# A change to a kernel

A Trainium2 kernel in Tile for eight cores. Each change is traced through the code before it is run; then its result is given, and at the end why.

## The inputs

From the reference program:

~~~python
kernel_name = 'mk_pixart_seq_d1_seqx_r2_af0890'
~~~

The reference program's inputs, by name, type and shape, before any split over the cores:

~~~text
x: bfloat16 [16, 100, 512]
cond_1024: bfloat16 [16, 512]
ctx_1024: bfloat16 [16, 722, 512]
L0_xcond_W_mod: bfloat16 [512, 3072]
L0_xcond_b_mod: bfloat16 [3072]
L0_xcond_W_qkv: bfloat16 [512, 1536]
L0_xcond_b_qkv: bfloat16 [1536]
L0_xcond_W_proj: bfloat16 [512, 512]
L0_xcond_b_proj: bfloat16 [512]
L0_xcond_W_qc: bfloat16 [512, 512]
L0_xcond_b_qc: bfloat16 [512]
L0_xcond_W_kvc: bfloat16 [512, 1024]
L0_xcond_b_kvc: bfloat16 [1024]
L0_xcond_W_cproj: bfloat16 [512, 512]
L0_xcond_b_cproj: bfloat16 [512]
L0_xcond_W_mlp1: bfloat16 [512, 2048]
L0_xcond_b_mlp1: bfloat16 [2048]
L0_xcond_W_mlp2: bfloat16 [2048, 512]
L0_xcond_b_mlp2: bfloat16 [512]
~~~

## The kernel

This version passes the check below.

~~~python
from contextlib import ExitStack
import concourse.bass as bass
import concourse.tile as tile
from concourse import mybir
from concourse.masks import make_identity
BF = mybir.dt.bfloat16
F32 = mybir.dt.float32
AF = mybir.ActivationFunctionType
ALU = mybir.AluOpType
P = "L0_xcond_"
NB = 2
T = 100
S = 722
H = 512
C = 4
SCALE = 32.0 ** -0.5
KT = 122
NKT = 6
KROWS = [122, 122, 122, 122, 122, 112]
EPS = 1e-6
I32 = mybir.dt.int32
RSQRT_MAGIC = 0x5F3759DF
SUM_MAX = 2.0 ** 40
SYNC = mybir.DependencyInfo(mybir.DependencyClass.Sync, mybir.DependencyReason.DATA)
def input_shard_spec():
    m = ("core_a", "core_b", "hbm")
    return {
        "x": (m, None, None),
        P + "W_mod": (None, m),
        P + "b_mod": (m,),
        "ctx_1024": (m, None, None),
    }
ACT_T = [[True, True, True], [False, True, False]]
ACT_K = [[False, True] * 4, [False] * 8]
ACT_V = [[False] * 6, [False] * 6]
ORDER = """
cols1 x_T1 cols1 x_stat1 x_T1 x_T0 x_stat0 x_T0 ctx_T00 x_stat1 centre0 ctx_T00 x_stat0 ctx_stat00 x_rstd
centre0 ctx_stat00 mod1_4 fold0 ctx_T02 ctx_stat05 x_rstd x_apply0 centre0 ctx_T02 ctx_T04 centre0 centre0
centre0 x_mod0 x_apply1 ctx_T04 x_mod0 x_mod1 x_mod1 k001 ctx_stat05 ctx_stat04 ctx_stat03 k001 k010
ctx_stat04 ctx_stat03 ctx_stat02 ctx_stat02 mod1_16 ctx_stat01 self_q1 k010 ctx_stat01 ctx_rstd0 self_q1
self_q0 ctx_rstd0 ctx_rstd0 self_k0 self_q0 self_k0 self_v0 self_v0 self_scores0 self_scores0 cols2 fold0
cols2 self_scores0 fold0 self_v1 fold1 x2_base0 ctx_stat11 x_base0 x_base0 ctx_stat11 self_attn0 x_base1
self_v1 x_base1 self_attn0 self_k1 ctx_stat14 self_attn0 self_k1 k000 ctx_stat14 ctx_stat15 x2_base1
self_attn0 self_attn0 self_scores1 self_scores1 centre1 k000 ctx_stat15 self_scores1 ctx_stat13 k020
ctx_stat12 centre1 k020 centre1 self_attn1 k030 self_attn1 ctx_stat13 ctx_stat12 ctx_stat10 centre1 self_proj0
self_attn1 k030 k011 self_attn1 self_attn1 centre1 self_proj0 self_proj1 k011 self_proj0 ln20 centre1
ctx_stat10 ctx_rstd1 ctx_rstd1 ln20 self_proj1 ctx_rstd1 ln20 ln20 ln20 v00 ln20 ln20 ln20 ln20 k021 v00
cross_q0 k021 self_proj1 ln21 cross_q0 k031 cs00 k031 cs00 v01 cs00 v02 v01 cs03 ctx_T10 v02 cs03 cs03 v03
ctx_T10 ln21 v03 cs01 ln21 cs01 ln21 ln21 pv00 ctx_T12 ln21 cs01 v05 ctx_T12 pv01 v05 cs04 ln21 cs04 ctx_T14
v04 cs04 ctx_T14 k101 ln21 v04 k101 cs05 cs05 k100 ln21 cross_q1 cs05 k100 cross_q1 k110 cs02 k130 k110 cs02
cs02 k130 k120 k121 k120 cs11 k111 k121 cs11 cs11 v10 k111 cs10 v10 cs10 k131 cs10 v14 k131 cs15 v14 cs15 v12
cs15 v12 v11 cs13 pv02 v11 cs13 pv03 cs13 pv04 pv05 cross_norm0 cs12 cross_norm0 fold1 fold1 v13 cross_norm0
cross_norm0 x1_base0 cs12 cross_out0 cs12 v13 x1_base1 cross_out0 pv10 cs14 cs14 ln30 v15 cs14 ln30 v15 ln30
pv11 pv12 ln30 pv13 ln30 ln30 ln30 pv14 x2_base0 ln30 pv15 ln30 ln30 ln30 cross_norm1 ln30 ln30 mlp1_01
cross_norm1 cross_norm1 cross_norm1 cross_out1 mlp1_01 mlp1_01 mlp1_01 mlp1_01 cross_out1 ln31 mlp1_00 ln31
mlp1_00 ln31 ln31 mlp1_00 mlp1_00 mlp1_00 mlp1_02 mlp1_02 mlp1_02 ln31 mlp1_02 ln31 mlp1_02 ln31 mlp1_03 ln31
x2_base1 ln31 ln31 ln31 mlp1_10 mlp1_03 mlp1_03 mlp1_03 mlp1_03 mlp1_10 mlp1_11 mlp1_10 mlp1_10 mlp1_10 flag
flag flag OPEN GUARD mlp2_00 mlp1_11 mlp1_11 mlp1_11 mlp1_13 mlp1_11 mlp2_00 mlp1_12 mlp1_13 mlp1_13 mlp2_00
mlp1_13 mlp1_13 mlp1_12 mlp2_00 mlp1_12 mlp1_12 mlp1_12 mlp2_00 mlp2_10 mlp2_00 mlp2_10 mlp2_10 mlp2_10
mlp2_00 mlp2_10 mlp2_10 send10 mlp2_11 mlp2_00 mlp2_00 mlp2_00 send00 mlp2_11 mlp2_11 mlp2_11 mlp2_11 mlp2_11
send11
""".split()
class InOrder:
    def __init__(self, tc, eng):
        self._tc, self._eng = tc, eng
    def __getattr__(self, name):
        f = getattr(self._eng, name)
        def call(*a, **k):
            return self._tc.keep_in_program_order(f(*a, **k))
        return call
def kernel(tc, ins, outs):
    nc = tc.nc
    out = outs[0]
    with ExitStack() as st:
        W = st.enter_context(tc.tile_pool(name="w", bufs=1))
        sb = st.enter_context(tc.tile_pool(name="sb", bufs=2))
        ps_s = st.enter_context(tc.tile_pool(name="ps_s", bufs=2, space=bass.MemoryType.PSUM))
        ps_x = st.enter_context(tc.tile_pool(name="ps_x", bufs=2, space=bass.MemoryType.PSUM))
        ps_a = st.enter_context(tc.tile_pool(name="ps_a", bufs=1, space=bass.MemoryType.PSUM))
        body(nc, tc, ins, out, W, sb, ps_s, ps_x, ps_a)
def body(nc, tc, ins, out, W, sb, ps_s, ps_x, ps_a):
    PE, ACT, DVE, POOL, q = (InOrder(tc, e) for e in (nc.tensor, nc.scalar, nc.vector, nc.gpsimd, nc.sync))
    def wt(shape, name, dt=BF, tag=None):
        return W.tile(shape, dt, name=name, tag=tag or name)
    def st(shape, name, dt=BF, tag=None, bufs=None):
        kw = {"bufs": bufs} if bufs else {}
        return sb.tile(shape, dt, name=name, tag=tag or name, **kw)
    def xps(shape, name, dt=F32):
        return ps_x.tile(shape, dt, name=name, tag="x")
    def sps(shape, name, dt=F32):
        return ps_s.tile(shape, dt, name=name, tag="s")
    nc.scalar.preload_act_table_set("natural_log_exp_and_others")
    x_nat = wt([T, NB, H], "x_nat")
    w_mod = wt([128, C, 3 * 128], "w_mod")
    w_qkv = wt([128, C, 3 * H], "w_qkv")
    w_proj = wt([128, C, H], "w_proj")
    w_qc = wt([128, C, H], "w_qc")
    w_kvc = [wt([128, C, H], "w_kc"), wt([128, C, H], "w_vc")]
    w_cproj = wt([128, C, H], "w_cproj")
    w_1 = wt([128, C, 4 * H], "w_1")
    w_2 = wt([128, 4 * C, H], "w_2")
    ctx_nat = [wt([KT, NKT, H], f"ctx_nat{b}") for b in range(NB)]
    ident = wt([128, 128], "ident")
    rows = [wt([67, 128], "rows0"), wt([12, 128], "rows1"), wt([36, 128], "rows2")]
    rmap = {}
    fill = [0, 0, 0]
    def wsrc(n):
        return ins[P + n].rearrange("(k p) n -> p k n", p=128)
    def row_loads(i, eng, names):
        for n in names:
            src = ins["cond_1024"].rearrange("b (k d) -> (b k) d", d=128) if n == "c" else \
                ins[P + n].rearrange("(k d) -> k d", d=128)
            if n == "b_kvc":
                src = src[C:2 * C, :]
            k = src.shape[0]
            r = fill[i]
            eng.dma_start(out=rows[i][r:r + k, :], in_=src)
            rmap[n] = (i, r)
            fill[i] += k
    def ctx_load(b, part):
        src, dst = ins["ctx_1024"][b], ctx_nat[b]
        if part == 0:
            q.dma_start(out=dst[:, 0:2, :], in_=src[0:2 * KT, :].rearrange("(t p) d -> p t d", p=KT))
        else:
            q.dma_start(out=dst[:, 2:5, :], in_=src[2 * KT:5 * KT, :].rearrange("(t p) d -> p t d", p=KT))
            q.dma_start(out=dst[0:KROWS[5], 5, :], in_=src[5 * KT:S, :])
    make_identity(nc, ident[:])
    row_loads(0, q, ("c",))
    row_loads(0, ACT, ("b_mod",))
    row_loads(1, ACT, ("b_qkv",))
    q.dma_start(out=w_mod[:], in_=wsrc("W_mod"))
    ctx_load(0, 0)
    q.dma_start(out=x_nat[:], in_=ins["x"].rearrange("b t d -> t b d"))
    q.dma_start(out=w_kvc[0][:], in_=wsrc("W_kvc")[:, :, 0:H])
    ctx_load(0, 1)
    def late_loads(after):
        g = q.dma_start(out=w_qkv[:, :, 0:2 * H], in_=wsrc("W_qkv")[:, :, 0:2 * H])
        tc.add_manual_dep(g.ins, after.ins.name, SYNC, reason="exchange first")
        q.dma_start(out=w_qkv[:, :, 2 * H:3 * H], in_=wsrc("W_qkv")[:, :, 2 * H:3 * H])
        q.dma_start(out=w_proj[:], in_=wsrc("W_proj"))
        row_loads(2, q, ("b_proj", "b_qc", "b_cproj", "b_mlp1", "b_mlp2", "b_kvc"))
        q.dma_start(out=w_qc[:], in_=wsrc("W_qc"))
        q.dma_start(out=w_kvc[1][:], in_=wsrc("W_kvc")[:, :, H:2 * H])
        ctx_load(1, 0)
        ctx_load(1, 1)
        q.dma_start(out=w_cproj[:], in_=wsrc("W_cproj"))
        q.dma_start(out=w_1[:], in_=wsrc("W_mlp1"))
        q.dma_start(out=w_2[:], in_=wsrc("W_mlp2"))
    ones32 = wt([128, 32], "ones32")
    DVE.memset(ones32[:], 1.0)
    onesH = wt([128, 128], "onesH")
    DVE.memset(onesH[:], 1.0 / H)
    eps_t = wt([128, 1], "eps_t", F32)
    DVE.memset(eps_t[:], EPS)
    warm = wt([128, H], "warm")
    DVE.memset(warm[:], 0.0)
    def ps_a_tile(name, tag):
        return ps_a.tile([128, 512], F32, name=name, tag=tag)
    def pe_warm(n):
        ps = ps_a_tile("warm_ps", "acc")
        for _ in range(n):
            PE.matmul(ps[:], lhsT=onesH[:], rhs=warm[:], start=True, stop=True)
    colt = [None] * 3
    def to_cols(i):
        n = rows[i].shape[0]
        cp = xps([128, n], f"cols_ps{i}", BF)
        PE.transpose(cp[:], rows[i][:], ident[0:n, 0:n])
        colt[i] = wt([128, n], f"cols{i}", F32)
        DVE.tensor_copy(out=colt[i][:], in_=cp[:])
    def col(n, k=0, cnt=1):
        i, r = rmap[n]
        return colt[i][:, r + k:r + k + cnt]
    def bcast(v, n=T):
        return v.unsqueeze(2).to_broadcast([128, v.shape[1], n])
    def mm4(ps, w, c0, rhs):
        for k in range(C):
            PE.matmul(ps, lhsT=w[:, k, c0:c0 + 128], rhs=rhs(k), start=(k == 0), stop=(k == C - 1))
    def proj_one(w, c0, rhs, name):
        ps = xps([128, C, T], name)
        for m in range(C):
            mm4(ps[:, m, :], w, c0 + m * 128, lambda k: rhs[:, k, :])
        return ps
    def layernorm_T(dst, xb, name, newton=False):
        sq = st([128, C, T], name + "sq", tag="lnsq")
        DVE.tensor_tensor(out=sq[:], in0=xb, in1=xb, op=ALU.mult)
        yield
        ps = xps([128, 2, T], name + "ps")
        for i, s_ in enumerate((xb, sq)):
            for k in range(C):
                PE.matmul(ps[:, i, :], lhsT=onesH[:], rhs=s_[:, k, :], start=(k == 0), stop=(k == C - 1))
        yield
        msq = st([128, T], name + "msq", F32, tag="lnmsq")
        ACT.activation(out=msq[:], in_=ps[:, 0, :], func=AF.Square)
        yield
        m = st([128, T], name + "m", tag="lnm")
        DVE.tensor_copy(out=m[:], in_=ps[:, 0, :])
        yield
        rs = st([128, T], name + "rs", tag="lnrs")
        if newton:
            DVE.scalar_tensor_tensor(out=msq[:], in0=ps[:, 1, :], scalar=EPS, in1=msq[:], op0=ALU.add, op1=ALU.subtract)
            y = st([128, T], name + "y", F32, tag="nwy")
            t = st([128, T], name + "t", F32, tag="nwt")
            DVE.tensor_scalar(out=t[:].bitcast(I32), in0=msq[:].bitcast(I32), scalar1=1, scalar2=None,
                              op0=ALU.arith_shift_right)
            DVE.tensor_scalar(out=y[:].bitcast(I32), in0=t[:].bitcast(I32), scalar1=-1.0, scalar2=float(RSQRT_MAGIC),
                              op0=ALU.mult, op1=ALU.add)
            for i in range(2):
                DVE.tensor_tensor(out=t[:], in0=y[:], in1=y[:], op=ALU.mult)
                DVE.scalar_tensor_tensor(out=t[:], in0=t[:], scalar=-0.5, in1=msq[:], op0=ALU.mult, op1=ALU.mult)
                DVE.scalar_tensor_tensor(out=(rs if i else y)[:], in0=t[:], scalar=1.5, in1=y[:], op0=ALU.add,
                                         op1=ALU.mult)
            yield
        else:
            DVE.tensor_tensor(out=msq[:], in0=ps[:, 1, :], in1=msq[:], op=ALU.subtract)
            yield
            ACT.activation(out=msq[:], in_=msq[:], func=AF.Ln, bias=eps_t[:])
            yield
            ACT.activation(out=rs[:], in_=msq[:], func=AF.Exp, scale=-0.5)
            yield
        DVE.tensor_tensor(out=dst, in0=xb, in1=m[:].unsqueeze(1).to_broadcast([128, C, T]), op=ALU.subtract)
        yield
        DVE.tensor_tensor(out=dst, in0=dst, in1=rs[:].unsqueeze(1).to_broadcast([128, C, T]), op=ALU.mult)
    def score_mm(dst, q_, k, k0, rows_, g, j):
        PE.matmul(dst, lhsT=k[32 * j:32 * j + 32, g, k0:k0 + rows_], rhs=q_[32 * j:32 * j + 32, g],
                  start=True, stop=True)
    def sum_mm(sm, p, rows_, first, last):
        for j in range(4):
            PE.matmul(sm[32 * j:32 * j + 32, 0:C * T], lhsT=ones32[0:rows_, :], rhs=p[0:rows_, j, :],
                      start=first, stop=last, skip_group_check=True, tile_position=(0, 32 * j))
    def pv_mm(acc, p, v, rows_, first, last):
        for g in range(C):
            for j in range(4):
                h = 4 * g + j
                PE.matmul(acc[32 * j:32 * j + 32, g * T:(g + 1) * T],
                          lhsT=v[0:rows_, h * 32:(h + 1) * 32], rhs=p[0:rows_, j, g * T:(g + 1) * T],
                          start=(first and g == 0), stop=last, skip_group_check=True,
                          tile_position=(0, 32 * j))
    def pv_norm(acc, sm, dst, name, n):
        rc = st([128, C * T], name + "rc", F32, tag="rc")
        ACT.activation(out=rc[:], in_=sm[:, 0:C * T], func=AF.Ln)
        yield
        ACT.activation(out=rc[:], in_=rc[:], func=AF.Exp, scale=-1.0)
        yield
        DVE.tensor_tensor(out=dst, in0=acc[:, 0:C * T].rearrange("p (c t) -> p c t", c=C),
                          in1=rc[:].rearrange("p (c t) -> p c t", c=C), op=ALU.mult)
        yield
        j = st([128, C * T], name + "j", tag="junk")
        DVE.scalar_tensor_tensor(out=j[:], in0=sm[:, 0:C * T], scalar=1.0, in1=rc[:], op0=ALU.mult, op1=ALU.add,
                                 accum_out=chk[:, n:n + 1])
    pe_warm(6)
    to_cols(0)
    sil = wt([128, 64], "sil", F32)
    ACT.activation(out=sil[:], in_=col("c", 0, 64), func=AF.Exp, scale=-1.0)
    DVE.tensor_scalar(out=sil[:], in0=sil[:], scalar1=1.0, scalar2=None, op0=ALU.add)
    DVE.reciprocal(out=sil[:], in_=sil[:])
    silb = wt([128, 16, C], "silb")
    DVE.tensor_tensor(out=silb[:].rearrange("p b k -> p (b k)"), in0=sil[:], in1=col("c", 0, 64), op=ALU.mult)
    pe_warm(4)
    mod_ps = xps([128, 3, 16], "mod_ps")
    for m in range(3):
        for k in range(C):
            PE.matmul(mod_ps[:, m, :], lhsT=w_mod[:, k, m * 128:(m + 1) * 128], rhs=silb[:, :, k],
                      start=(k == 0), stop=(k == C - 1))
    mod_s = wt([128, 8, 3, NB], "mod_s", F32)
    for m in range(3):
        mod_done = DVE.tensor_scalar(
            out=mod_s[:, :, m, :], in0=mod_ps[:, m, :].rearrange("p (s b) -> p s b", b=NB),
            scalar1=col("b_mod", m), scalar2=None, op0=ALU.add)
    late_loads(mod_done)
    modT = wt([128, 24, NB], "modT", F32)
    mod_v = modT[:].rearrange("p (r m) b -> p r (m b)", r=8)
    with tc.collective(replica_groups=[list(range(8))], shared_outs=[mod_v], sems=1) as cc:
        (recv,) = cc.sems
        inc = cc.remote_dma_broadcast_einops(mod_v, mod_s[:].rearrange("p s m b -> p s (m b)"), remote_sem=recv,
                                             rearrange="R p S f -> S p R f")
        cc.wait_inc(recv, inc, acquire=[mod_v])
    def per_b(shape, name, dt=BF, tag=None):
        return [wt(shape, f"{name}{b}", dt, f"{tag}{b}" if tag else None) for b in range(NB)]
    xn = per_b([T, H], "xn")
    xm = per_b([128, C, T], "xm")
    qT = per_b([128, C, T], "qT")
    kT = per_b([128, C, T], "kT")
    vS = per_b([T, H], "vS")
    pS = per_b([T, 4, C * T], "pS")
    xT = per_b([128, C, T], "xT")
    xbase = per_b([128, C, T], "xbase")
    x1 = per_b([128, C, T], "x1_")
    xq = per_b([128, C, T], "xq")
    qcT = per_b([128, C, T], "qcT")
    ctxT = per_b([128, C, S], "ctxT")
    KcT = per_b([128, C, S], "KcT")
    Vc = per_b([KT, NKT, H], "Vc")
    x2 = per_b([128, C, T], "x2_")
    x2g = per_b([128, C, T], "x2g_")
    chk = wt([128, 2 * NB], "chk", F32)
    okj = wt([128, 2 * NB], "okj")
    okn = wt([128, 1], "okn")
    flag = wt([1, 1], "flag", I32)
    xm2 = per_b([128, C, T], "xm2_")
    hT = per_b([128, 16, T], "hT", tag="ctx_nat")
    rsC = per_b([128, NKT], "rsC", F32)
    rsS = per_b([128, NKT], "rsS", F32)
    mvC = per_b([128, NKT, 2], "mvC", F32)
    mvX = wt([128, NB, 2], "mvX", F32)
    rsX = wt([128, NB], "rsX", F32)
    oS, oC, xl = per_b([128, C, T], "oS"), per_b([128, C, T], "oC"), per_b([128, C, T], "xl")
    bias_p = [wt([128, C], "bias_p0", F32), wt([128, C], "bias_p1", F32)]
    x3 = per_b([128, C, T], "x3_")
    PIECES = [1, 2]
    on = [[wt([T, H // PIECES[b]], f"on{b}{i}") for i in range(PIECES[b])] for b in range(NB)]
    accs, acss = [None] * NB, [None] * NB
    pC = [[None] * NKT for _ in range(NB)]
    POOL.memset(mvC[0][:], 1.0)
    POOL.memset(mvC[1][:], 1.0)
    def to_cols_u(i):
        n = rows[i].shape[0]
        cp = xps([128, n], f"cols_ps{i}", BF)
        PE.transpose(cp[:], rows[i][:], ident[0:n, 0:n])
        yield
        DVE.tensor_copy(out=colt[i][:], in_=cp[:])
    def row_stats(mv, src):
        bs = st([128, 6], "bs", F32, bufs=6)
        DVE.bn_stats(out=bs[0:src.shape[0], :], in_=src)
        yield
        DVE.bn_aggr(out=mv[0:src.shape[0], :], in_=bs[0:src.shape[0], :])
    def x_stat(b):
        return row_stats(mvX[:, b, :], x_nat[:, b, :])
    def x_rstd():
        ACT.activation(out=rsX[0:T, :], in_=mvX[0:T, :, 1], func=AF.Ln, bias=eps_t[0:T, :])
        yield
        ACT.activation(out=rsX[0:T, :], in_=rsX[0:T, :], func=AF.Exp, scale=-0.5)
    def x_apply(b):
        DVE.tensor_scalar(out=xn[b][:], in0=x_nat[:, b, :], scalar1=mvX[0:T, b, 0:1], scalar2=rsX[0:T, b:b + 1],
                          op0=ALU.subtract, op1=ALU.mult)
        yield
    def mod_one(s0):
        DVE.tensor_scalar(out=modT[:, s0:s0 + 4, :], in0=modT[:, s0:s0 + 4, :], scalar1=1.0,
                          scalar2=None, op0=ALU.add)
        yield
    def transposed(src, name):
        xp = xps([128, C, T], name, BF)
        for k in range(C):
            PE.transpose(xp[:, k, :], src[:, k * 128:(k + 1) * 128], ident[0:T, 0:T])
        return xp
    def x_T(b):
        xp = transposed(x_nat[:, b, :], f"x_ps{b}")
        yield
        ACT.copy(out=xT[b][:], in_=xp[:])
    def x_mod(b):
        xp = transposed(xn[b], f"xn_ps{b}")
        yield
        for k in range(C):
            if b == 0:
                DVE.tensor_scalar(out=xm[b][:, k, :], in0=xp[:, k, :], scalar1=modT[:, 4 + k, b:b + 1],
                                  scalar2=modT[:, k, b:b + 1], op0=ALU.mult, op1=ALU.add)
            else:
                ACT.activation(out=xm[b][:, k, :], in_=xp[:, k, :], func=AF.Identity,
                               scale=modT[:, 4 + k, b:b + 1], bias=modT[:, k, b:b + 1])
    def self_q(b):
        ps = proj_one(w_qkv, 0, xm[b], f"q_ps{b}")
        yield
        DVE.tensor_tensor(out=qT[b][:], in0=ps[:], in1=bcast(col("b_qkv", 0, 4)), op=ALU.add)
    def self_k(b):
        ps = proj_one(w_qkv, H, xm[b], f"k_ps{b}")
        yield
        ACT.copy(out=kT[b][:], in_=ps[:])
    def self_v(b):
        ps = xps([128, H], f"v_ps{b}")
        for k in range(C):
            PE.matmul(ps[0:T, :], lhsT=xm[b][:, k, :], rhs=w_qkv[:, k, 2 * H:3 * H],
                      start=(k == 0), stop=(k == C - 1))
        yield
        DVE.tensor_copy(out=vS[b][:], in_=ps[0:T, :])
    def scores(dst, name, q_, k_, k0, r, scale):
        pss = [sps([128, 2, 512], f"{name}_{pr}") for pr in range(2)]
        for g in range(C):
            for j in range(4):
                score_mm(pss[j // 2][0:r, j % 2, g * T:(g + 1) * T], q_, k_, k0, r, g, j)
        for pr in range(2):
            yield
            ACT.activation(out=dst[0:r, 2 * pr:2 * pr + 2, :], in_=pss[pr][0:r, :, 0:C * T], func=AF.Exp, scale=scale)
    def self_scores(b):
        return scores(pS[b], f"ss{b}", qT[b], kT[b], 0, T, SCALE)
    def acc_pair(name):
        return (ps_a_tile(f"acc_{name}", "acc"), ps_a_tile(f"sm_{name}", "sm"))
    def self_attn(b):
        acc, sm = acc_pair(f"s{b}")
        sum_mm(sm, pS[b], T, True, True)
        pv_mm(acc, pS[b], vS[b], T, True, True)
        yield
        yield from pv_norm(acc, sm, oS[b][:], f"so{b}", b)
    def fold_bias(i, w, bv, bo):
        r = st([128, C], f"bvr{i}", tag="bvr")
        DVE.tensor_copy(out=r[:], in_=bv())
        yield
        ps = xps([128, C], f"bf_ps{i}")
        for m in range(C):
            mm4(ps[:, m:m + 1], w, m * 128, lambda k: r[:, k:k + 1])
        yield
        DVE.tensor_tensor(out=bias_p[i][:], in0=ps[:], in1=bo(), op=ALU.add)
    def x_base(b):
        gb = st([128, C], f"gb{b}", F32, tag="gb")
        POOL.tensor_tensor(out=gb[:], in0=modT[:, 8:12, b], in1=bias_p[0][:], op=ALU.mult)
        yield
        POOL.tensor_tensor(out=xbase[b][:], in0=xT[b][:], in1=bcast(gb[:]), op=ALU.add)
    def self_proj(b):
        ps = proj_one(w_proj, 0, oS[b], f"pr_ps{b}")
        yield
        g = st([128, C, T], f"xg{b}", tag="xg")
        DVE.tensor_tensor(out=g[:], in0=ps[:], in1=bcast(modT[:, 8:12, b]), op=ALU.mult)
        yield
        DVE.tensor_tensor(out=xq[b][:], in0=g[:], in1=xbase[b][:], op=ALU.add)
    def x1_base(b):
        POOL.tensor_tensor(out=x1[b][:], in0=xq[b][:], in1=bcast(bias_p[1][:]), op=ALU.add)
        yield
    def ln2(b):
        return layernorm_T(xl[b][:], xq[b][:], f"ln2_{b}")
    def cross_q(b):
        ps = proj_one(w_qc, 0, xl[b], f"qc_ps{b}")
        yield
        DVE.tensor_tensor(out=qcT[b][:], in0=ps[:], in1=bcast(col("b_qc", 0, 4)), op=ALU.add)
    def centre(i, engs):
        ps = xps([128, H], f"wm_ps{i}")
        for k in range(C):
            PE.matmul(ps[:], lhsT=onesH[:], rhs=w_kvc[i][:, k, :], start=(k == 0), stop=(k == C - 1))
        yield
        wm = st([128, H], f"wm{i}", tag="wm")
        ACT.copy(out=wm[:], in_=ps[:])
        for k, eng in enumerate(engs):
            yield
            eng.tensor_tensor(out=w_kvc[i][:, k, :], in0=w_kvc[i][:, k, :], in1=wm[:], op=ALU.subtract)
    def ctx_T(b, t2, act=True):
        n = KROWS[t2] + KROWS[t2 + 1]
        ps = xps([128, C, 2 * KT], f"cxT{b}{t2}", BF)
        for t in (t2, t2 + 1):
            r, o = KROWS[t], (t - t2) * KT
            for k in range(C):
                PE.transpose(ps[:, k, o:o + r], ctx_nat[b][0:r, t, k * 128:(k + 1) * 128], ident[0:r, 0:r])
        yield
        dst = ctxT[b][:, :, t2 * KT:t2 * KT + n]
        if act:
            ACT.copy(out=dst, in_=ps[:, :, 0:n])
        else:
            DVE.tensor_copy(out=dst, in_=ps[:, :, 0:n])
    def ctx_stat(b, t):
        return row_stats(mvC[b][:, t, :], ctx_nat[b][0:KROWS[t], t, :])
    def ctx_rstd(b):
        ACT.activation(out=rsC[b][0:KT, :], in_=mvC[b][0:KT, :, 1], func=AF.Ln, bias=eps_t[0:KT, :])
        yield
        ACT.activation(out=rsC[b][0:KT, :], in_=rsC[b][0:KT, :], func=AF.Exp, scale=-0.5)
        yield
        POOL.tensor_scalar(out=rsS[b][0:KT, :], in0=rsC[b][0:KT, :], scalar1=SCALE, scalar2=None, op0=ALU.mult)
    def k_proj(b, m, hf, act):
        ps = xps([128, 361], f"kc{b}{m}{hf}")
        mm4(ps[:], w_kvc[0], m * 128, lambda k: ctxT[b][:, k, hf * 361:(hf + 1) * 361])
        yield
        dst = KcT[b][:, m, hf * 361:(hf + 1) * 361]
        if act:
            ACT.copy(out=dst, in_=ps[:])
        else:
            DVE.tensor_copy(out=dst, in_=ps[:])
    def v_proj(b, t, act):
        r = KROWS[t]
        ps = xps([128, 512], f"vc{b}{t}")
        for k in range(C):
            PE.matmul(ps[0:r, :], lhsT=ctxT[b][:, k, t * KT:t * KT + r], rhs=w_kvc[1][:, k, :],
                      start=(k == 0), stop=(k == C - 1))
        yield
        if act:
            ACT.activation(out=Vc[b][0:r, t, :], in_=ps[0:r, :], func=AF.Copy, scale=rsC[b][0:r, t:t + 1])
        else:
            DVE.tensor_scalar(out=Vc[b][0:r, t, :], in0=ps[0:r, :], scalar1=rsC[b][0:r, t:t + 1], scalar2=None,
                              op0=ALU.mult)
    def cross_scores(b, t):
        pC[b][t] = st([KT, 4, C * T], f"pc{b}{t}", tag="p_cross", bufs=9)
        r = KROWS[t]
        yield from scores(pC[b][t], f"cs{b}{t}", qcT[b], KcT[b], t * KT, r, rsS[b][0:r, t:t + 1])
    def cross_pv(b, t):
        if t == 0:
            accs[b] = acc_pair(f"c{b}")
        acc, sm = accs[b]
        sum_mm(sm, pC[b][t], KROWS[t], t == 0, t == NKT - 1)
        pv_mm(acc, pC[b][t], Vc[b][:, t], KROWS[t], t == 0, t == NKT - 1)
        yield
    def flag_up():
        DVE.tensor_scalar(out=okj[:], in0=chk[:], scalar1=SUM_MAX, scalar2=None, op0=ALU.is_le, op1=ALU.add,
                          accum_out=okn[:])
        yield
        ps = xps([1, 1], "ok_ps")
        PE.matmul(ps[:], lhsT=okn[:], rhs=ones32[:, 0:1], start=True, stop=True)
        yield
        DVE.tensor_scalar(out=flag[:], in0=ps[:], scalar1=128.0 * 2 * NB - 0.5, scalar2=None, op0=ALU.is_lt)
    def cross_norm(b):
        yield from pv_norm(*accs[b], oC[b][:], f"co{b}", NB + b)
    def cross_out(b):
        ps = proj_one(w_cproj, 0, oC[b], f"cp_ps{b}")
        yield
        DVE.tensor_tensor(out=x2[b][:], in0=ps[:], in1=x1[b][:], op=ALU.add)
    def ln3(b):
        yield from layernorm_T(xm2[b][:], x2[b][:], f"ln3_{b}", newton=b == 1)
        for k in range(C):
            yield
            DVE.tensor_scalar(out=xm2[b][:, k, :], in0=xm2[b][:, k, :], scalar1=modT[:, 16 + k, b:b + 1],
                              scalar2=modT[:, 12 + k, b:b + 1], op0=ALU.mult, op1=ALU.add)
    def x2_base(b):
        gm = st([128, C], f"gbm{b}", F32, tag="gbm")
        POOL.tensor_tensor(out=gm[:], in0=modT[:, 20:24, b], in1=col("b_mlp2", 0, 4), op=ALU.mult)
        yield
        POOL.tensor_tensor(out=x2g[b][:], in0=x2[b][:], in1=bcast(gm[:]), op=ALU.add)
    def mlp1(b, i):
        ps = xps([128, C, T], f"m1_{b}{i}")
        for m in range(C):
            mm4(ps[:, m, :], w_1, (i * C + m) * 128, lambda k: xm2[b][:, k, :])
        for m in range(C):
            yield
            c = i * C + m
            ACT.activation(out=hT[b][:, c, :], in_=ps[:, m, :], func=AF.Gelu_apprx_tanh, bias=col("b_mlp1", c))
    def mlp2(b, i):
        n = C // PIECES[b]
        ps = xps([128, n, T], f"m2_{b}{i}")
        for m in range(n):
            if m:
                yield
            for k in range(16):
                PE.matmul(ps[:, m, :], lhsT=w_2[:, k, (i * n + m) * 128:(i * n + m + 1) * 128],
                          rhs=hT[b][:, k, :], start=(k == 0), stop=(k == 15))
        for m in range(n):
            yield
            c = i * n + m
            DVE.scalar_tensor_tensor(out=x3[b][:, c, :], in0=ps[:, m, :], scalar=modT[:, 20 + c, b:b + 1],
                                     in1=x2g[b][:, c, :], op0=ALU.mult, op1=ALU.add)
        yield
        o_ps = sps([128, n * 128], f"o_ps{b}{i}", BF)
        for m in range(n):
            PE.transpose(o_ps[0:T, m * 128:(m + 1) * 128], x3[b][:, i * n + m, :], ident[:])
        yield
        DVE.tensor_copy(out=on[b][i][:], in_=o_ps[0:T, :])
    F = {}
    def key_scale(b):
        row, hi, lo = F["rs_row"], F["rs_hi"], F["rs_lo"]
        for t in range(NKT):
            r = KROWS[t]
            src = rsC[b][0:r, t:t + 1].to_broadcast([r, T])
            DVE.tensor_copy(out=hi[0:r, :], in_=src)
            DVE.tensor_tensor(out=lo[0:r, :], in0=src, in1=hi[0:r, :], op=ALU.subtract)
            ps = xps([128, KT], "rs_ps")
            for i, part in enumerate((hi, lo)):
                PE.matmul(ps[0:T, 0:r], lhsT=part[0:r, :], rhs=ident[0:r, 0:r], start=(i == 0), stop=(i == 1))
            DVE.tensor_copy(out=row[:, t * KT:t * KT + r], in_=ps[0:T, 0:r])
        return row
    def safe_attn(dst, q_, k_, vs, rows_, row):
        n = sum(rows_)
        halves = [(0, n)] if n <= 512 else [(0, n // 2), (n // 2, n // 2)]
        for g in range(C):
            acc = ps_a_tile("safe_acc", "acc")
            for j in range(4):
                s_ps = sps([128, 2, 512], "safe_s")
                s_sb, p, pb = (F[k][:, 0:n] for k in ("s", "p", "pb"))
                pt, m, z = F["pt"], F["m"], F["z"]
                for i, (o, w) in enumerate(halves):
                    PE.matmul(s_ps[0:T, i, 0:w], lhsT=q_[32 * j:32 * j + 32, g, :],
                              rhs=k_[32 * j:32 * j + 32, g, o:o + w], start=True, stop=True)
                    if row is None:
                        DVE.tensor_copy(out=s_sb[:, o:o + w], in_=s_ps[0:T, i, 0:w])
                    else:
                        DVE.tensor_tensor(out=s_sb[:, o:o + w], in0=s_ps[0:T, i, 0:w], in1=row[:, o:o + w], op=ALU.mult)
                DVE.tensor_reduce(out=m[:], in_=s_sb, axis=mybir.AxisListType.X, op=ALU.max)
                DVE.tensor_scalar(out=m[:], in0=m[:], scalar1=-SCALE, scalar2=None, op0=ALU.mult)
                ACT.activation(out=p, in_=s_sb, func=AF.Exp, scale=SCALE, bias=m[:])
                DVE.tensor_reduce(out=z[:], in_=p, axis=mybir.AxisListType.X, op=ALU.add)
                DVE.reciprocal(out=z[:], in_=z[:])
                DVE.tensor_scalar(out=pb, in0=p, scalar1=z[:], scalar2=None, op0=ALU.mult)
                pt_ps = xps([128, len(rows_), T], "safe_pt_ps", BF)
                o = 0
                for t, r in enumerate(rows_):
                    PE.transpose(pt_ps[0:r, t, :], pb[:, o:o + r], ident[0:T, 0:T])
                    DVE.tensor_copy(out=pt[0:r, t, :], in_=pt_ps[0:r, t, :])
                    o += r
                h = 4 * g + j
                for t, r in enumerate(rows_):
                    PE.matmul(acc[32 * j:32 * j + 32, 0:T], lhsT=vs(t)[0:r, h * 32:(h + 1) * 32], rhs=pt[0:r, t, :],
                              start=(t == 0), stop=(t == len(rows_) - 1), skip_group_check=True,
                              tile_position=(0, 32 * j))
            DVE.tensor_copy(out=dst[:, g, :], in_=acc[:, 0:T])
    def redo(b):
        def run(gen):
            for _ in gen:
                pass
        safe_attn(oS[b], qT[b], kT[b], lambda t: vS[b], [T], None)
        for f in (self_proj, x1_base, ln2, cross_q):
            run(f(b))
        safe_attn(oC[b], qcT[b], KcT[b], lambda t: Vc[b][:, t], KROWS, key_scale(b))
        run(cross_out(b))
        for f in (ln3, x2_base):
            if f"{f.__name__}{b}" in begun:
                run(f(b))
        for i in range(4):
            if f"mlp1_{b}{i}" in begun:
                run(mlp1(b, i))
    def guard():
        for n in begun:
            for _ in U[n]:
                pass
        E = mybir.EngineType
        for k, shape, dt, tag in (("rs_row", [T, S], F32, "w_vc"), ("rs_hi", [KT, T], BF, "xn0"),
                                  ("rs_lo", [KT, T], BF, "xn1"), ("s", [T, S], F32, "w_kc"), ("p", [T, S], F32, "w_qkv"),
                                  ("pb", [T, S], BF, "pS0"), ("pt", [KT, NKT, T], BF, "pS1"),
                                  ("m", [T, 1], F32, None), ("z", [T, 1], F32, None)):
            F[k] = wt(shape, "safe_" + k, dt, tag)
        bad = nc.values_load(flag[:], engines=[E.Activation, E.DVE, E.PE, E.Pool], min_val=0, max_val=1)
        with tc.If(bad > 0):
            for b in range(NB):
                redo(b)
    ov = out.rearrange("(r b) t d -> b t r d", b=NB)
    sends = [(b, i) for b in range(NB) for i in range(PIECES[b])]
    every = [wt([T, 8, H // PIECES[b]], f"every{b}{i}", tag=("ctxT0", "ctxT1", "w_mod")[n])
             for n, (b, i) in enumerate(sends)]
    def send(b, i):
        n, w = sends.index((b, i)), H // PIECES[b]
        e, sem = every[n], cc.sems[n]
        inc = cc.remote_dma_broadcast_einops(e[:], on[b][i][:], remote_sem=sem, repeat="R p f -> S p R f")
        cc.wait_inc(sem, inc, acquire=[e[:]])
        nc.sync.dma_start(out=ov[b][:, :, i * w:(i + 1) * w], in_=e[:])
        yield
    U = {}
    def unit(name, gen):
        U[name] = gen
    for i in (1, 2):
        colt[i] = wt([128, rows[i].shape[0]], f"cols{i}", F32)
        unit(f"cols{i}", to_cols_u(i))
    unit("x_rstd", x_rstd())
    for s0 in (4, 16):
        unit(f"mod1_{s0}", mod_one(s0))
    unit("fold0", fold_bias(0, w_proj, lambda: col("b_qkv", 8, 4), lambda: col("b_proj", 0, 4)))
    unit("fold1", fold_bias(1, w_cproj, lambda: col("b_kvc", 0, 4), lambda: col("b_cproj", 0, 4)))
    unit("centre0", centre(0, (DVE, DVE, POOL, POOL)))
    unit("centre1", centre(1, (POOL, POOL, POOL, POOL)))
    for b in range(NB):
        for f in (x_stat, x_apply, x_T, x_mod, self_q, self_k, self_v, self_scores, self_attn, x_base, self_proj,
                  x1_base, ln2, cross_q, ctx_rstd, cross_norm, cross_out, ln3, x2_base):
            unit(f"{f.__name__}{b}", f(b))
        for t in range(NKT):
            unit(f"ctx_stat{b}{t}", ctx_stat(b, t))
            unit(f"v{b}{t}", v_proj(b, t, ACT_V[b][t]))
            unit(f"cs{b}{t}", cross_scores(b, t))
            unit(f"pv{b}{t}", cross_pv(b, t))
        for t in range(0, NKT, 2):
            unit(f"ctx_T{b}{t}", ctx_T(b, t, ACT_T[b][t // 2]))
        for m in range(C):
            for hf in range(2):
                unit(f"k{b}{m}{hf}", k_proj(b, m, hf, ACT_K[b][2 * m + hf]))
            unit(f"mlp1_{b}{m}", mlp1(b, m))
        for i in range(PIECES[b]):
            unit(f"mlp2_{b}{i}", mlp2(b, i))
            unit(f"send{b}{i}", send(b, i))
    unit("flag", flag_up())
    begun = {}
    def step(n):
        if n == "warm":
            return pe_warm(1)
        if n == "GUARD":
            return guard()
        begun[n] = True
        next(U[n], None)
    with ExitStack() as stack:
        for n in ORDER:
            if n == "OPEN":
                cc = stack.enter_context(tc.collective(replica_groups=[list(range(8))], shared_outs=[e[:] for e in every],
                                                       sems=len(sends)))
            else:
                step(n)
~~~

## The check

Each version is built for the chip and then run in the instruction-level simulator with its race detector on. The run must end, and the outputs must be finite and agree with the reference within bounds. A version can fail by a data race, a semaphore race, a deadlock, NaN or inf, wrong values, a read of memory that it has not written, or a refusal by the build. The simulator fills memory that was never written with NaN and refuses most reads of bytes that still belong to an earlier tile. Tile gives a tile its slot at its first write; tiles of one tag take their slots in the order in which the code first writes them, while other ready work may be reordered; a deadlock over slots is found when the kernel is built.

## Change 1, to the kernel above

~~~diff
--- before.py
+++ after.py
@@ -34,31 +34,30 @@
 ACT_K = [[False, True] * 4, [False] * 8]
 ACT_V = [[False] * 6, [False] * 6]
 ORDER = """
-cols1 x_T1 cols1 x_stat1 x_T1 x_T0 x_stat0 x_T0 ctx_T00 x_stat1 centre0 ctx_T00 x_stat0 ctx_stat00 x_rstd
-centre0 ctx_stat00 mod1_4 fold0 ctx_T02 ctx_stat05 x_rstd x_apply0 centre0 ctx_T02 ctx_T04 centre0 centre0
-centre0 x_mod0 x_apply1 ctx_T04 x_mod0 x_mod1 x_mod1 k001 ctx_stat05 ctx_stat04 ctx_stat03 k001 k010
-ctx_stat04 ctx_stat03 ctx_stat02 ctx_stat02 mod1_16 ctx_stat01 self_q1 k010 ctx_stat01 ctx_rstd0 self_q1
-self_q0 ctx_rstd0 ctx_rstd0 self_k0 self_q0 self_k0 self_v0 self_v0 self_scores0 self_scores0 cols2 fold0
-cols2 self_scores0 fold0 self_v1 fold1 x2_base0 ctx_stat11 x_base0 x_base0 ctx_stat11 self_attn0 x_base1
-self_v1 x_base1 self_attn0 self_k1 ctx_stat14 self_attn0 self_k1 k000 ctx_stat14 ctx_stat15 x2_base1
-self_attn0 self_attn0 self_scores1 self_scores1 centre1 k000 ctx_stat15 self_scores1 ctx_stat13 k020
-ctx_stat12 centre1 k020 centre1 self_attn1 k030 self_attn1 ctx_stat13 ctx_stat12 ctx_stat10 centre1 self_proj0
-self_attn1 k030 k011 self_attn1 self_attn1 centre1 self_proj0 self_proj1 k011 self_proj0 ln20 centre1
-ctx_stat10 ctx_rstd1 ctx_rstd1 ln20 self_proj1 ctx_rstd1 ln20 ln20 ln20 v00 ln20 ln20 ln20 ln20 k021 v00
-cross_q0 k021 self_proj1 ln21 cross_q0 k031 cs00 k031 cs00 v01 cs00 v02 v01 cs03 ctx_T10 v02 cs03 cs03 v03
-ctx_T10 ln21 v03 cs01 ln21 cs01 ln21 ln21 pv00 ctx_T12 ln21 cs01 v05 ctx_T12 pv01 v05 cs04 ln21 cs04 ctx_T14
-v04 cs04 ctx_T14 k101 ln21 v04 k101 cs05 cs05 k100 ln21 cross_q1 cs05 k100 cross_q1 k110 cs02 k130 k110 cs02
-cs02 k130 k120 k121 k120 cs11 k111 k121 cs11 cs11 v10 k111 cs10 v10 cs10 k131 cs10 v14 k131 cs15 v14 cs15 v12
-cs15 v12 v11 cs13 pv02 v11 cs13 pv03 cs13 pv04 pv05 cross_norm0 cs12 cross_norm0 fold1 fold1 v13 cross_norm0
-cross_norm0 x1_base0 cs12 cross_out0 cs12 v13 x1_base1 cross_out0 pv10 cs14 cs14 ln30 v15 cs14 ln30 v15 ln30
-pv11 pv12 ln30 pv13 ln30 ln30 ln30 pv14 x2_base0 ln30 pv15 ln30 ln30 ln30 cross_norm1 ln30 ln30 mlp1_01
-cross_norm1 cross_norm1 cross_norm1 cross_out1 mlp1_01 mlp1_01 mlp1_01 mlp1_01 cross_out1 ln31 mlp1_00 ln31
-mlp1_00 ln31 ln31 mlp1_00 mlp1_00 mlp1_00 mlp1_02 mlp1_02 mlp1_02 ln31 mlp1_02 ln31 mlp1_02 ln31 mlp1_03 ln31
-x2_base1 ln31 ln31 ln31 mlp1_10 mlp1_03 mlp1_03 mlp1_03 mlp1_03 mlp1_10 mlp1_11 mlp1_10 mlp1_10 mlp1_10 flag
-flag flag OPEN GUARD mlp2_00 mlp1_11 mlp1_11 mlp1_11 mlp1_13 mlp1_11 mlp2_00 mlp1_12 mlp1_13 mlp1_13 mlp2_00
-mlp1_13 mlp1_13 mlp1_12 mlp2_00 mlp1_12 mlp1_12 mlp1_12 mlp2_00 mlp2_10 mlp2_00 mlp2_10 mlp2_10 mlp2_10
-mlp2_00 mlp2_10 mlp2_10 send10 mlp2_11 mlp2_00 mlp2_00 mlp2_00 send00 mlp2_11 mlp2_11 mlp2_11 mlp2_11 mlp2_11
-send11
+cols1 x_T1 x_T1 cols1 ctx_stat01 ctx_T00 x_stat1 x_T0 ctx_T00 ctx_stat01 fold0 x_stat1 x_stat0 x_T0 ctx_T02
+ctx_stat04 ctx_T04 ctx_stat02 ctx_T02 ctx_stat04 ctx_stat02 x_stat0 ctx_stat00 ctx_T04 centre0 ctx_stat03
+x_rstd x_rstd ctx_stat00 ctx_stat03 x_apply0 x_apply1 x_mod0 ctx_stat05 centre0 mod1_4 ctx_stat05 x_mod0
+centre0 x_mod1 ctx_rstd0 ctx_rstd0 x_mod1 centre0 self_q0 centre0 centre0 mod1_16 flag self_q0 self_k0
+ctx_rstd0 k011 self_k0 self_v0 k011 k021 self_v0 self_scores0 k021 fold0 self_scores0 cols2 cols2 fold0 fold1
+x2_base1 self_scores0 x_base1 self_q1 ctx_stat11 x_base0 x_base1 ctx_stat10 k000 x_base0 self_q1 ctx_stat13
+self_attn0 x2_base0 self_k1 k000 self_attn0 ctx_stat13 self_attn0 ctx_stat11 ctx_stat10 ctx_stat12 k020
+self_k1 self_attn0 centre1 k020 ctx_stat12 self_attn0 self_proj0 centre1 ctx_stat15 centre1 ctx_stat14
+self_scores1 self_v1 self_scores1 self_proj0 centre1 ctx_stat15 self_proj0 self_scores1 ctx_stat14 ln20 k031
+self_v1 ctx_rstd1 centre1 ctx_rstd1 k031 ln20 k030 ln20 ln20 centre1 ln20 ln20 ln20 self_attn1 k030 ln20 k010
+self_attn1 ln20 ctx_rstd1 self_attn1 cross_q0 k010 self_attn1 v00 cross_q0 self_attn1 self_proj1 v00 cs01
+self_proj1 v02 cs01 self_proj1 ln21 cs01 k001 v02 k001 cs00 ln21 cs00 v01 ln21 ln21 ln21 cs00 ln21 ctx_T10 v01
+ln21 cs02 ln21 ctx_T10 pv00 cs02 ln21 pv01 cs02 ctx_T12 v04 ctx_T12 cs03 v04 v05 cs03 cs03 ctx_T14 v05 pv02
+ctx_T14 cs05 cross_q1 cs05 v13 cs05 cross_q1 k120 v13 cs04 k120 k131 cs04 k100 cs04 k131 k111 k100 k121 k111
+k101 k121 v14 k101 k130 v14 cs13 k130 k110 cs13 v12 cs13 k110 v03 v12 fold1 cs10 v03 cs10 fold1 x1_base1 pv03
+cs10 pv04 x1_base0 pv05 cs11 cross_norm0 v11 cs11 cs11 flag v11 cross_norm0 flag cs14 cross_norm0 v15 cs14
+cross_norm0 cs14 cross_out0 v15 cs12 cross_out0 v10 cs12 ln30 x2_base0 cs12 ln30 v10 ln30 ln30 cs15 ln30 ln30
+pv10 ln30 cs15 pv11 pv12 cs15 pv13 pv14 ln30 pv15 ln30 ln30 cross_norm1 ln30 ln30 cross_norm1 ln30 cross_norm1
+mlp1_02 cross_norm1 mlp1_00 mlp1_02 mlp1_02 mlp1_02 mlp1_02 mlp1_00 mlp1_03 mlp1_00 mlp1_00 mlp1_00 cross_out1
+mlp1_03 mlp1_03 mlp1_03 mlp1_03 cross_out1 mlp1_01 ln31 x2_base1 ln31 mlp1_01 mlp1_01 ln31 ln31 ln31 mlp1_01
+mlp1_01 ln31 OPEN GUARD mlp2_00 mlp2_00 mlp2_00 mlp2_00 ln31 mlp2_00 ln31 ln31 ln31 ln31 mlp2_00 mlp2_00
+mlp1_10 mlp2_00 mlp2_00 mlp1_10 mlp1_13 mlp1_10 mlp2_00 send00 mlp1_10 mlp1_10 mlp1_13 mlp1_11 mlp1_13 mlp1_13
+mlp1_13 mlp1_11 mlp1_12 mlp1_11 mlp1_11 mlp1_11 mlp1_12 mlp1_12 mlp1_12 mlp1_12 mlp2_10 mlp2_10 mlp2_10
+mlp2_11 mlp2_10 mlp2_10 mlp2_11 mlp2_11 mlp2_10 send10 mlp2_11 mlp2_11 mlp2_11 send11
 """.split()
 class InOrder:
     def __init__(self, tc, eng):
~~~

### Trace

**Step 1. The hunk.**
There is one hunk, and it replaces the whole `ORDER` string. No tile, tag, shape, bank count, semaphore or engine call is edited. `ORDER` decides when each generator advances, so it decides which write precedes which read in program order. Touched through it are:
- PSUM tags "x" and "s" (two slots each) and "acc"/"sm" (one each);
- - SBUF rings such as `p_cross`, `bs`, `gb`, `gbm`, `bvr`;
- - `W` tiles such as `xq`, `KcT`, `Vc`, `bias_p`, `chk`, `okn`, `flag`;
- the sends.

**Step 2. Opening units.**
Does any early unit read a column tile or statistic too soon?
- `cols1` appears twice (transpose, then copy) before the first `fold0`, which reads `col("b_qkv", 8, 4)`. That read is covered.
- Both `x_stat1` and both `x_stat0` steps precede `x_rstd`, whose two steps precede `x_apply0`.
- `mod1_4` stands before the second `x_mod0`, which uses `modT[:, 4 + k, b:b + 1]`.
- All six `ctx_stat0t` units reach their second step (`ctx_stat05` last) before `ctx_rstd0`.

`mvC` is also filled by `POOL.memset(mvC[0][:], 1.0)`, so the short tile's unwritten rows hold ones.

**Step 3. Centring and folds.**
`centre` takes six steps: the matmul, then `wm`, then four subtractions.
- `centre0` is listed six times before `k011`, the first reader of `w_kvc[0]` through `k_proj`.
- `centre1` is listed six times before `v00`.
- `fold0`'s third step follows both `cols2` steps, which give it `b_proj`. The first `x_base1` comes after that.
- `fold1`'s third step, after the second `cs10`, immediately precedes `x1_base1`.

These orders hold.

**Step 4. Cross-attention readers.**
- `cs01` reads keys 122 to 243, which lie in half 0. `k000`, `k020`, `k030` and `k010` have all finished when it starts, and `cross_q0` has had its second step.
- `cs02` reads keys 244 to 365, which straddle column 361. `k011`, `k021`, `k031` and `k001` are finished; `k001`'s second step is just before `cs00`.
- `pv03` needs `Vc[0][:, 3]`, and `v03`'s second step is earlier on the same line of `ORDER`.
- `pv02` follows `cs02`'s third step and `v02`'s second.

No reader is moved ahead of its writer here.

**Step 5. PSUM slots.**
Could three "x" tiles be open at once, so that program order waits on a later release? Sample spots:
- At `self_v0 k011 k021 self_v0`, `self_v0` and `k011` are open; `k011` closes before `k021` opens.
- At `k110 v03 v12 fold1 cs10 v03`, `v03` and `v12` are open; `v12` closes before `fold1`'s matmul.
- At `flag v11`, `v11` and `ok_ps` are open; both close before `v15`.
- `mlp2_00` frees its bank on its eighth step, after `mlp1_10` opens and before `mlp1_13`.

None of these reaches three.

**Step 6. The tail.**
- `mlp2_00` appears ten times before `send00`: four matmul groups, four scale-adds, the transposes and the copy.
- `mlp2_10` and `mlp2_11` appear six times each before their sends.
- `GUARD` runs with `ln31` half done. `for n in begun: for _ in U[n]` exhausts it, so later `ln31` names are empty.
- All `mlp1_0i` have finished before `mlp2_00`.

**Step 7. `flag`.**
Its first listing is now in `centre0 centre0 mod1_16 flag self_q0`, far ahead of its second and third (`cs11 flag v11` and `cross_norm0 flag cs14`). The first step issues
`DVE.tensor_scalar(out=okj[:], in0=chk[:], scalar1=SUM_MAX, ... accum_out=okn[:])`.

Who has written `chk` by then? A search for writers gives one place, in `pv_norm`: `accum_out=chk[:, n:n + 1]`. It is reached by `self_attn` (columns 0 and 1) and `cross_norm` (columns 2 and 3).

In the new order the first `self_attn0` stands after `self_scores0`, several lines below this `flag`. `self_attn1`, `cross_norm0` and `cross_norm1` are later still. No memset touches `chk`; the memsets cover `ones32`, `onesH`, `eps_t`, `warm` and `mvC`.

So the read of all four columns, 128 partitions by 4 fp32, precedes every write in program order.

**Step 8. Can scheduling rescue it?**
Could the read be postponed past the writes? Dependencies follow the access history in traced order. The read comes first, so the later writes become write-after-read and are ordered behind it. The DVE calls also go through `InOrder`, that is `keep_in_program_order`, and the writers are DVE instructions too. The read therefore executes first on every schedule.

`chk` has its own tag in a `bufs=1` pool. At the read it has no first write and hence no slot given by one.

**Step 9. What would follow if execution went on.**
With NaN in `chk`, `is_le` against `SUM_MAX` would presumably be false. `okn` would be 0, the sum would fall below 511.5, and `flag` would be 1. `guard` would then take `redo` for both batches. That could even yield good numbers, so the values themselves need not betray the fault. The read of unwritten bytes is still the first event, and the check names such a read as a failure.

A second effect is that the guard no longer looks at any real softmax sum. Even the third step precedes `cross_norm1`. That is secondary.

**Step 10. Weighing.**
Steps 2 to 6 found no other misplaced unit. Step 7 is certain on every schedule: `chk` is read before its only writers. The forecast is a refused read of never-written memory at `flag_up`'s first instruction. Less likely is a complaint recorded as NaN, or a build refusal because the tile has no slot. A pass would need the unwritten read to be tolerated and the redo path to stay within bounds, which is improbable.

Verdict before the run: it reads memory that it has not written, or goes out of bounds (chance of passing: 4 in 100).

### Result

The version read memory that it had not written, or went out of bounds.

~~~text
concourse.bass_interp.WorkerFailure: Worker process crashed during simulation: 1 (exit code 1), 2 (exit code 1), 3 (exit code 1), 4 (exit code 1), 5 (exit code 1), 6 (exit code 1), 7 (exit code 1)
Worker 1 raised RuntimeError: Attempt to read data for sbuf tensor chk_241 (id: 63) accessed memory that's uninitialized
(The other workers' errors are in this exception's `raised`, and on stderr.)
~~~

## Trying a fix

Step 7 found it: `chk_241` in worker 1's message is `chk`, read by the first `flag`. Step 9 named the rest: a repair must put all three listings behind the fourth `cross_norm1`, before `GUARD`. Directly before `OPEN` both hold, and no open "x" tile is unread.

~~~diff
--- before.py
+++ after.py
@@ -38,5 +38,5 @@
 ctx_stat04 ctx_T04 ctx_stat02 ctx_T02 ctx_stat04 ctx_stat02 x_stat0 ctx_stat00 ctx_T04 centre0 ctx_stat03
 x_rstd x_rstd ctx_stat00 ctx_stat03 x_apply0 x_apply1 x_mod0 ctx_stat05 centre0 mod1_4 ctx_stat05 x_mod0
-centre0 x_mod1 ctx_rstd0 ctx_rstd0 x_mod1 centre0 self_q0 centre0 centre0 mod1_16 flag self_q0 self_k0
+centre0 x_mod1 ctx_rstd0 ctx_rstd0 x_mod1 centre0 self_q0 centre0 centre0 mod1_16 self_q0 self_k0
 ctx_rstd0 k011 self_k0 self_v0 k011 k021 self_v0 self_scores0 k021 fold0 self_scores0 cols2 cols2 fold0 fold1
 x2_base1 self_scores0 x_base1 self_q1 ctx_stat11 x_base0 x_base1 ctx_stat10 k000 x_base0 self_q1 ctx_stat13
@@ -50,10 +50,10 @@
 ctx_T14 cs05 cross_q1 cs05 v13 cs05 cross_q1 k120 v13 cs04 k120 k131 cs04 k100 cs04 k131 k111 k100 k121 k111
 k101 k121 v14 k101 k130 v14 cs13 k130 k110 cs13 v12 cs13 k110 v03 v12 fold1 cs10 v03 cs10 fold1 x1_base1 pv03
-cs10 pv04 x1_base0 pv05 cs11 cross_norm0 v11 cs11 cs11 flag v11 cross_norm0 flag cs14 cross_norm0 v15 cs14
+cs10 pv04 x1_base0 pv05 cs11 cross_norm0 v11 cs11 cs11 v11 cross_norm0 cs14 cross_norm0 v15 cs14
 cross_norm0 cs14 cross_out0 v15 cs12 cross_out0 v10 cs12 ln30 x2_base0 cs12 ln30 v10 ln30 ln30 cs15 ln30 ln30
 pv10 ln30 cs15 pv11 pv12 cs15 pv13 pv14 ln30 pv15 ln30 ln30 cross_norm1 ln30 ln30 cross_norm1 ln30 cross_norm1
 mlp1_02 cross_norm1 mlp1_00 mlp1_02 mlp1_02 mlp1_02 mlp1_02 mlp1_00 mlp1_03 mlp1_00 mlp1_00 mlp1_00 cross_out1
 mlp1_03 mlp1_03 mlp1_03 mlp1_03 cross_out1 mlp1_01 ln31 x2_base1 ln31 mlp1_01 mlp1_01 ln31 ln31 ln31 mlp1_01
-mlp1_01 ln31 OPEN GUARD mlp2_00 mlp2_00 mlp2_00 mlp2_00 ln31 mlp2_00 ln31 ln31 ln31 ln31 mlp2_00 mlp2_00
+mlp1_01 ln31 flag flag flag OPEN GUARD mlp2_00 mlp2_00 mlp2_00 mlp2_00 ln31 mlp2_00 ln31 ln31 ln31 ln31 mlp2_00 mlp2_00
 mlp1_10 mlp2_00 mlp2_00 mlp1_10 mlp1_13 mlp1_10 mlp2_00 send00 mlp1_10 mlp1_10 mlp1_13 mlp1_11 mlp1_13 mlp1_13
 mlp1_13 mlp1_11 mlp1_12 mlp1_11 mlp1_11 mlp1_11 mlp1_12 mlp1_12 mlp1_12 mlp1_12 mlp2_10 mlp2_10 mlp2_10
~~~

All four columns of `chk` are written before `okj` is computed, and `flag` is complete before `values_load`. At that place `mlp1_01` has had its five steps and `ln31` its sixth, so either "x" slot can be taken by `ok_ps`. The other units keep the new order; a recount of their steps, rings and accumulators shows no second early read. A fault hidden behind the first one remains possible, but it weighs little. Chance of passing: 91 in 100.

The patched version passed the check.

The run confirms that the reordered kernel passes with `flag` behind all writers of `chk`; it was not run on a chip. The patch cures the fault and gives up only the early `flag` entries. The text before the patch says that a repair "must put all three listings" before `GUARD`. False: only the first must stand between the fourth `cross_norm1` and `GUARD`, whose `for n in begun` loop exhausts `flag`. Directly after that `cross_norm1` also fits.

## Why change 1 failed

The rule that decides the case stands in the check: a read of memory that the version has not written is a failure. Before the change all three `flag` entries stood directly before `OPEN`, behind every `self_attn` and `cross_norm` entry, so the guard tested sums of this run.

What a chip does with such a read is not shown here. If it returned leftover bytes, the overflow guard would decide on them instead of this run's sums, so an overflowing softmax could go unrepaired or the redo could run needlessly (not run).

The trace in hindsight. The deciding work is step 7, with step 8 ruling out any rescue by scheduling. The patched version moves nothing but `flag` and passes, which bears step 7 out.

Step 6's ten entries of `mlp2_00` before `send00` hold on recount. So does step 5's count for `mlp2_00`: seven entries precede `mlp1_10`, and the eighth follows it.

Step 5 sampled spots only; the pass of the patched version covers the rest of that order. Step 9's "presumably" and its NaN path are a guess that the stop never reached. Step 10's doubt about a build refusal is settled: the program was built and ran.

To carry over. When an order list of generator steps is reshuffled, keep each read behind the writes whose values it needs, for every column it reads, especially for a tile like `chk` that has no memset and is filled by several units.
